# A change to a kernel

A Trainium2 kernel in Tile for eight cores. Each change is traced through the code before it is run; then its result is given, and at the end why.

## The inputs

From the reference program:

~~~python
kernel_name = 'mk_seq_postln_d1_jaxref_r8_92af12'
~~~

The reference program's inputs, by name, type and shape, before any split over the cores:

~~~text
L0_attn_x: bfloat16 [8, 1024, 128]
L0_attn_gamma: bfloat16 [128]
L0_attn_beta: bfloat16 [128]
L0_attn_f_in_w: bfloat16 [512, 128]
L0_attn_f_conv_w: bfloat16 [256, 1, 4]
L0_attn_f_conv_b: bfloat16 [256]
L0_attn_f_xproj_w: bfloat16 [40, 256]
L0_attn_f_dt_w: bfloat16 [256, 8]
L0_attn_f_dt_b: bfloat16 [256]
L0_attn_f_A_log: bfloat16 [256, 16]
L0_attn_f_D: bfloat16 [256]
L0_attn_f_out_w: bfloat16 [128, 256]
L0_attn_b_in_w: bfloat16 [512, 128]
L0_attn_b_conv_w: bfloat16 [256, 1, 4]
L0_attn_b_conv_b: bfloat16 [256]
L0_attn_b_xproj_w: bfloat16 [40, 256]
L0_attn_b_dt_w: bfloat16 [256, 8]
L0_attn_b_dt_b: bfloat16 [256]
L0_attn_b_A_log: bfloat16 [256, 16]
L0_attn_b_D: bfloat16 [256]
L0_attn_b_out_w: bfloat16 [128, 256]
L0_ffn_Wg: bfloat16 [128, 8]
L0_ffn_bg: bfloat16 [8]
L0_ffn_W0: bfloat16 [8, 128, 512]
L0_ffn_b0: bfloat16 [8, 512]
L0_ffn_W1: bfloat16 [8, 128, 512]
L0_ffn_b1: bfloat16 [8, 512]
L0_ffn_W2: bfloat16 [8, 512, 128]
L0_ffn_b2: bfloat16 [8, 128]
~~~

## The kernel

This version passes the check below. Lines that stand in the diff are not repeated here, as marked.

~~~python
import concourse.bass as bass
import concourse.tile as tile
from concourse import mybir
F32 = mybir.dt.float32
FR = mybir.dt.float32r
BF = mybir.dt.bfloat16
HF = mybir.dt.float16
ACT = mybir.ActivationFunctionType
ALU = mybir.AluOpType
AX = mybir.AxisListType
EPS = 1e-5
T = 1024
K = 512
def input_shard_spec():
    return {"L0_attn_x": (("core_a", "core_b", "hbm"), None, None)}
def kernel(tc, ins, outs):
    nc = tc.nc
    out = outs[0]
    x = ins["L0_attn_x"]
    dirs = ("f", "b")
    def P_(d, name):
        return ins["L0_attn_%s_%s" % (d, name)]
# ... lines 23 to 30 stand in the diff
        nc.sync.dma_start(out=X[0][:], in_=xv[0])
        inw, cw, xpw, dtw, alog, outw, vec, rows = {}, {}, {}, {}, {}, {}, {}, {}
        vlist = {"f": [("gamma", ins["L0_attn_gamma"][:].rearrange("(h p) -> h p", h=1), 1),
                       ("beta", ins["L0_attn_beta"][:].rearrange("(h p) -> h p", h=1), 1)],
                 "b": [("b0", ins["L0_ffn_b0"][:].rearrange("e (c p) -> (e c) p", p=128), 32),
                       ("b1", ins["L0_ffn_b1"][:].rearrange("e (c p) -> (e c) p", p=128), 32)]}
        for d in dirs:
            for nm in ("conv_b", "dt_b", "D"):
                vlist[d].append((d + nm, P_(d, nm)[:].rearrange("(h p) -> h p", h=2), 2))
            NV = sum(n for _, _, n in vlist[d])
            vec[d] = cp.tile([NV, 128], BF, name="vec" + d)
            r0 = 0
            for nm, ap, n in vlist[d]:
                rows[nm] = (d, r0)
                r0 += n
        qs_ = {"f": (nc.scalar, nc.sync), "b": (nc.sync, nc.sync)}
        for d in dirs:
            e0, e1 = qs_[d]
            inw[d] = cp.tile([128, 4, 128], BF, name="inw" + d)
            e0.dma_start(out=inw[d][:], in_=P_(d, "in_w")[:, :].rearrange("(c p) k -> p c k", p=128))
            cw[d] = cp.tile([128, 2, 4], BF, name="cw" + d)
            e1.dma_start(out=cw[d][:], in_=P_(d, "conv_w")[:, 0, :].rearrange("(h p) j -> p h j", p=128))
            for i, (nm, ap, n) in enumerate(vlist[d]):
                r0 = rows[nm][1]
                (e0, e1)[i % 2].dma_start(out=vec[d][r0:r0 + n, :], in_=ap)
            if d == "f":
                nc.sync.dma_start(out=X[1][:], in_=xv[1])
            xpw[d] = cp.tile([40, 256], BF, name="xpw" + d)
            e1.dma_start(out=xpw[d][:], in_=P_(d, "xproj_w")[:, :])
            dtw[d] = cp.tile([128, 2, 8], BF, name="dtw" + d)
            e0.dma_start(out=dtw[d][:], in_=P_(d, "dt_w")[:, :].rearrange("(h p) r -> p h r", p=128))
            alog[d] = cp.tile([128, 2, 16], BF, name="alog" + d)
            e1.dma_start(out=alog[d][:], in_=P_(d, "A_log")[:, :].rearrange("(h p) n -> p h n", p=128))
            outw[d] = cp.tile([128, 256], BF, name="outw" + d)
            e1.dma_start(out=outw[d][:], in_=P_(d, "out_w")[:, :])
        Wg = cp.tile([128, 8], BF, name="Wg")
        nc.sync.dma_start(out=Wg[:], in_=ins["L0_ffn_Wg"][:, :])
        bg = cp.tile([1, 8], BF, name="bg")
        nc.sync.dma_start(out=bg[:], in_=ins["L0_ffn_bg"][:].rearrange("(o e) -> o e", o=1))
        b2 = cp.tile([8, 128], BF, name="b2")
        nc.sync.dma_start(out=b2[:], in_=ins["L0_ffn_b2"][:, :])
        W0 = cp.tile([128, 8, 512], BF, name="W0")
        W1 = cp.tile([128, 8, 512], BF, name="W1")
        W2 = cp.tile([128, 8, 4, 128], BF, name="W2")
        ones = cp.tile([128, 128], BF, name="ones")
        nc.vector.memset(ones[:], 1.0)
        mhalf = cp.tile([128, 8], F32, name="mhalf")
        nc.vector.memset(mhalf[:], -0.5)
        ident = cp.tile([128, 128], BF, name="ident")
        nc.gpsimd.affine_select(out=ident[:], in_=ones[:], pattern=[[-1, 128]], compare_op=ALU.is_equal,
                                fill=0.0, base=0, channel_multiplier=1)
        identr = cp.tile([128, 128], FR, name="identr")
        nc.vector.tensor_copy(out=identr[:], in_=ident[:])
        ident32 = cp.tile([128, 128], F32, name="ident32")
        nc.vector.tensor_copy(out=ident32[:], in_=ident[:])
        xhi = cp.tile([128, T + 6], HF, name="xhi")
        xlo = cp.tile([128, T + 6], HF, name="xlo")
        for t in (xhi, xlo):
            nc.gpsimd.memset(t[:, 0:3], 0.0)
            nc.gpsimd.memset(t[:, T + 3:T + 6], 0.0)
        r = cp.tile([128, 8, 128], F32, name="r")
        vecT, aneg, dgD, outwT, chi, clo, zwT, xpT, dtT, hst = {}, {}, {}, {}, {}, {}, {}, {}, {}, {}
        c_dram = {(d, q): dp.tile([16, K], F32, name="cd%s%d" % (d, q)) for d in dirs for q in range(2)}
        u32, sz, dt, duT, BT = {}, {}, {}, {}, {}
        def col(nm, i=0):
            d, r0 = rows[nm]
            return vecT[d][:, r0 + i:r0 + i + 1]
        scan_ctx = tc.sbuf_pool(name="scan", bufs=2)
        wp = scan_ctx.__enter__()
        def weights(d):
            vps = pp.tile([128, vec[d].shape[0]], BF, name="vps", **MM)
            n = vec[d].shape[0]
            nc.tensor.transpose(vps[:], vec[d][:], ident[0:n, 0:n])
# ... lines 104 to 112 stand in the diff
                                        in1=cw[d][:, h, :].unsqueeze(2).to_broadcast([128, 4, 128]), op=ALU.mult)
                ps = pp.tile([128, 512], F32, name="psw", **MM)
                nc.tensor.matmul(ps[:], lhsT=inw[d][:, h, :], rhs=dg[:].rearrange("p a b -> p (a b)"), start=True, stop=True)
                nc.scalar.copy(out=chi[d][:, h, :, :].rearrange("p a b -> p (a b)"), in_=ps[:])
                nc.vector.tensor_tensor(out=clo[d][:, h, :, :].rearrange("p a b -> p (a b)"), in0=ps[:],
                                        in1=chi[d][:, h, :, :].rearrange("p a b -> p (a b)"), op=ALU.subtract)
                yield
            tz = pp.tile([128, 2, 128], BF, name="tz", **MM)
# ... lines 121 to 127 stand in the diff
                nc.tensor.transpose(tx[:, h, :], xpw[d][:, h * 128:(h + 1) * 128], ident[0:40, 0:40])
            nc.scalar.copy(out=xpT[d][:, :, 0:8], in_=tx[:, :, 0:8])
# ... lines 130 to 136 stand in the diff
            nc.vector.tensor_copy(out=dtT[d][:], in_=td[:])
            aneg[d] = cp.tile([128, 2, 16], F32, name="aneg" + d)
            nc.scalar.activation(out=aneg[d][:], in_=alog[d][:], func=ACT.Exp)
            nc.vector.tensor_scalar_mul(aneg[d][:], aneg[d][:], -1.0)
            dgD[d] = cp.tile([128, 2, 128], F32, name="dgD" + d)
            for h in range(2):
                nc.vector.tensor_scalar_mul(dgD[d][:, h, :], ident32[:], col(d + "D", h))
            outwT[d] = cp.tile([128, 2, 128], F32, name="owT" + d)
            to = pp.tile([128, 2, 128], BF, name="to", **MM)
            for h in range(2):
                nc.tensor.transpose(to[:, h, :], outw[d][:, h * 128:(h + 1) * 128], ident[:])
            nc.scalar.copy(out=outwT[d][:], in_=to[:])
            hst[d] = cp.tile([128, 16, 2], F32, name="hst" + d)
            yield
        def ln(q):
            st = wp.tile([128, 4, 6], F32, name="st")
            mv = wp.tile([128, 4, 2], F32, name="mv")
            for c in range(4):
                nc.vector.bn_stats(out=st[:, c, :], in_=X[q][:, c, :])
                nc.vector.bn_aggr(out=mv[:, c, :], in_=st[:, c, :])
            rstd = wp.tile([128, 4], F32, name="rstd")
            nc.vector.tensor_scalar_add(rstd[:], mv[:, :, 1], EPS)
            nc.gpsimd.tensor_tensor(out=rstd[:], in0=rstd[:], in1=mhalf[:, 0:4], op=ALU.pow)
            yield
            xh = wp.tile([128, 4, 128], F32, name="xh", bufs=1)
            for c in range(4):
                nc.vector.tensor_scalar(out=xh[:, c, :], in0=X[q][:, c, :], scalar1=mv[:, c, 0:1], scalar2=rstd[:, c:c + 1],
                                        op0=ALU.subtract, op1=ALU.mult)
            tp = pp.tile([128, 4, 128], F32, name="tp", **MM)
            for c in range(4):
                nc.tensor.transpose(tp[:, c, :], xh[:, c, :], ident32[:])
            yield
            sl = slice(3 + q * K, 3 + q * K + K)
            x32 = wp.tile([128, K], F32, name="x32", bufs=1)
            nc.scalar.activation(out=xhi[:, sl].rearrange("k (p c) -> k c p", c=4), in_=tp[:], func=ACT.Identity,
                                 scale=col("gamma"), bias=col("beta"))
            nc.vector.tensor_scalar(out=x32[:].rearrange("k (p c) -> k c p", c=4), in0=tp[:],
                                    scalar1=col("gamma"), scalar2=col("beta"), op0=ALU.mult, op1=ALU.add)
# ... lines 175 to 187 stand in the diff
                pu.append(ps)
                k = 0
                for j in range(4):
                    o = 3 + q * K + (j - 3 if d == "f" else 3 - j)
# ... lines 192 to 218 stand in the diff
                nc.scalar.activation(out=dt[key][:, h, :], in_=ps2[:], func=ACT.Softplus, bias=col(d + "dt_b", h))
            yield
# ... lines 221 to 230 stand in the diff
                for c in range(2):
# ... lines 232 to 242 stand in the diff
        next(l0)
        next(w)
        next(l0)
        next(w)
# ... lines 247 to 258 stand in the diff
            yield 3
            nc.sync.dma_start(out=W1[:], in_=ins["L0_ffn_W1"][:, :, :].rearrange("e p h -> p e h"))
            yield
            nc.sync.dma_start(out=W0[:], in_=ins["L0_ffn_W0"][:, :, :].rearrange("e p h -> p e h"))
# ... lines 263 to 268 stand in the diff
        yps = {}
        mt = {}
        cnt = [0]
        def diag(i):
            ph, np_ = pairs[i]
            key = phases[ph][0:2]
            n = np_ * 2
            Dg = wp.tile([128, 4, 128, 2], FR, name="Dg", bufs=3)
            if i % 5 in (1, 3):
                for j in range(2):
                    nc.gpsimd.affine_select(out=Dg[:, :, :, j], in_=BT[key][:, :, n + j:n + j + 1].to_broadcast([128, 4, 128]),
                                            pattern=[[0, 4], [-1, 128]], compare_op=ALU.is_equal, fill=0.0, base=0, channel_multiplier=1)
            else:
                for c in range(4):
                    for j in range(2):
                        nc.scalar.activation(out=Dg[:, c, :, j], in_=ident[:], func=ACT.Copy, scale=BT[key][:, c, n + j:n + j + 1])
            return Dg
        def qmm(i, h, Dg):
            key = phases[pairs[i][0]][0:2]
            Q = pp.tile([128, K, 2], F32, name="Q%d" % h, tag="Q%d" % h)
            for c in range(4):
                nc.tensor.matmul(Q[:, c * 128:(c + 1) * 128, :].rearrange("p t j -> p (t j)"), lhsT=duT[key][:, c, h * 128:(h + 1) * 128],
                                 rhs=Dg[:, c, :, :].rearrange("p t j -> p (t j)"), start=True, stop=True)
            return Q
        def ymm(i, j):
            ph, np_ = pairs[i]
            key = phases[ph][0:2]
            if np_ == 0 and j == 0:
                yps[ph] = [pp.tile([128, K], F32, name="y%d" % h, tag="y%d" % h) for h in range(2)]
                for h in range(2):
                    nc.tensor.matmul(yps[ph][h][:], lhsT=dgD[key[0]][:, h, :], rhs=u32[key][:, h, :], start=True, stop=False)
            for h in range(2):
                nc.tensor.matmul(yps[ph][h][:], lhsT=identr[:], rhs=mt[(i, j)][:, h, :], start=False, stop=(np_ == 7 and j == 1))
# ... lines 302 to 308 stand in the diff
            d, q = phases[ph][0:2]
            po = pp.tile([128, 4, 128], F32, name="po", **MM)
            ygv = ygs[ph][:].rearrange("k h (p c) -> k h c p", c=4)
            for c in range(4):
                for h in range(2):
# ... lines 314 to 327 stand in the diff
            key = phases[ph][0:2]
            Cbs[g] = wp.tile([128, 4, K], F32, name="Cb", bufs=2)
            nc.sync.dma_start(out=Cbs[g][:], in_=c_dram[key][np_ * 2:np_ * 2 + 4, :].unsqueeze(0).to_broadcast([128, 4, K]))
        LAG = 2
        NP = len(pairs)
        gen = background()
        marks = [0]
        quota = 0.0
        def pump(n):
            for _ in range(n):
                v = next(gen, None)
                if v is not None:
                    marks[0] = v
        ms = tc.manual_schedule()
# ... lines 342 to 500 stand in the diff
~~~

## The check

Each version is built for the chip and then run in the instruction-level simulator with its race detector on. The run must end, and the outputs must be finite and agree with the reference within bounds. A version can fail by a data race, a semaphore race, a deadlock, NaN or inf, wrong values, a read of memory that it has not written, or a refusal by the build. The simulator fills memory that was never written with NaN and refuses most reads of bytes that still belong to an earlier tile. Tile gives a tile its slot at its first write; tiles of one tag take their slots in the order in which the code first writes them, while other ready work may be reordered; a deadlock over slots is found when the kernel is built. The race detector takes semaphore waits and drains, with what follows from them, as order. Queue order serves between TensorE's matmuls and transposes, except in the row-tile case below; on another engine it does not order a compute instruction's write after an earlier compute instruction's read, whatever the distance. It also counts as data races, when nothing orders them, two engines on one PSUM bank and 32-partition quadrant, reads included; two matmuls from different row tiles of one tiling mode into one bank and quadrant; and two Pool instructions in which different Q7 cores both read or both write the same 16 partitions, the cores being counted from each operand's start partition. A wait on an engine's compute instruction covers its earlier compute instructions. Most reads of SBUF or PSUM bytes last written under another tensor's name are refused, padding included.

## Change 1, to the kernel above

~~~diff
--- before.py
+++ after.py
@@ -23,8 +23,9 @@
     with (
         tc.sbuf_pool(name="const", bufs=1) as cp,
         tc.tile_pool(name="dram", bufs=1, space=bass.MemoryType.DRAM) as dp,
-        tc.psum_pool(name="ps", bufs=1) as pp,
     ):
+        ps_ctx = tc.psum_pool(name="ps", bufs=1)
+        pp = ps_ctx.__enter__()
         MM = dict(tag="mm", bufs=2)
         X = [cp.tile([128, 4, 128], BF, name="X%d" % q) for q in range(2)]
         xv = x[0].rearrange("(q p c) d -> q p c d", p=128, c=4)
@@ -104,9 +105,9 @@
             vecT[d] = cp.tile([128, n], F32, name="vecT" + d)
             nc.vector.tensor_copy(out=vecT[d][:], in_=vps[:])
             yield
-            chi[d] = wp.tile([128, 2, 4, 128], HF, name="chi", bufs=1)
-            clo[d] = wp.tile([128, 2, 4, 128], BF, name="clo", bufs=1)
-            zwT[d] = wp.tile([128, 2, 128], BF, name="zwT", bufs=1)
+            chi[d] = wp.tile([128, 2, 4, 128], HF, name="chi", bufs=2)
+            clo[d] = wp.tile([128, 2, 4, 128], BF, name="clo", bufs=2)
+            zwT[d] = wp.tile([128, 2, 128], BF, name="zwT", bufs=2)
             for h in range(2):
                 dg = wp.tile([128, 4, 128], BF, name="dg")
                 nc.vector.tensor_tensor(out=dg[:], in0=ident[:].unsqueeze(1).to_broadcast([128, 4, 128]),
@@ -121,7 +122,7 @@
             for h in range(2):
                 nc.tensor.transpose(tz[:, h, :], inw[d][:, 2 + h, :], ident[:])
             nc.scalar.copy(out=zwT[d][:], in_=tz[:])
-            xpT[d] = wp.tile([128, 2, 96], F32, name="xpT", bufs=1)
+            xpT[d] = wp.tile([128, 2, 96], F32, name="xpT", bufs=2)
             nc.gpsimd.memset(xpT[d][:], 0.0)
             tx = pp.tile([128, 2, 40], BF, name="tx", **MM)
             for h in range(2):
@@ -130,7 +131,7 @@
             nc.scalar.copy(out=xpT[d][:, :, 32:96].rearrange("p h (a b) -> p h a b", a=2)[:, :, :, 0:16],
                            in_=tx[:, :, 8:40].rearrange("p h (a b) -> p h a b", a=2))
             yield
-            dtT[d] = wp.tile([8, 2, 128], FR, name="dtT", bufs=1)
+            dtT[d] = wp.tile([8, 2, 128], FR, name="dtT", bufs=2)
             td = pp.tile([8, 2, 128], BF, name="td", **MM)
             for h in range(2):
                 nc.tensor.transpose(td[:, h, :], dtw[d][:, h, :], ident[:])
@@ -175,13 +176,26 @@
             nc.vector.tensor_sub(out=xlo[:, sl], in0=x32[:], in1=xhi[:, sl])
             nc.gpsimd.tensor_scalar_mul(r[:, q * 4:q * 4 + 4, :], X[q][:], 2.0)
             yield
-        def stage(d, q):
+        def stage(d, q, bg=True):
             key = (d, q)
             u32[key] = wp.tile([128, 2, K], F32, name="u32", bufs=3)
             sz[key] = wp.tile([128, 2, K], F32, name="sz", bufs=3)
             dt[key] = wp.tile([128, 2, K], F32, name="dt", bufs=3)
             duT[key] = wp.tile([128, 4, 256], FR, name="duT", bufs=3)
             BT[key] = wp.tile([128, 4, 16], F32, name="BT", bufs=3)
+            def zmm():
+                pz = []
+                for h in range(2):
+                    ps2 = pp.tile([128, 512], F32, name="psz", **MM)
+                    pz.append(ps2)
+                    for k, xt in enumerate((xhi, xlo)):
+                        nc.tensor.matmul(ps2[:], lhsT=zwT[d][:, h, :], rhs=xt[:, 3 + q * K:3 + q * K + K], start=(k == 0), stop=(k == 1))
+                return pz
+            if bg:
+                pz = zmm()
+                for h in range(2):
+                    nc.scalar.copy(out=sz[key][:, h, :], in_=pz[h][:])
+                yield
             pu = []
             for h in range(2):
                 ps = pp.tile([128, 512], F32, name="psu", **MM)
@@ -192,27 +206,30 @@
                     for wt, xt in ((chi, xhi), (chi, xlo), (clo, xhi)):
                         nc.tensor.matmul(ps[:], lhsT=wt[d][:, h, j, :], rhs=xt[:, o:o + K], start=(k == 0), stop=(k == 11))
                         k += 1
-                    if j == 1:
-                        yield
-                yield
+                        if k == 6:
+                            yield
+                if h == 0:
+                    yield
             for h in range(2):
                 nc.scalar.activation(out=u32[key][:, h, :], in_=pu[h][:], func=ACT.Silu, bias=col(d + "conv_b", h))
-            for h in range(2):
-                ps2 = pp.tile([128, 512], F32, name="psz", **MM)
-                for k, xt in enumerate((xhi, xlo)):
-                    nc.tensor.matmul(ps2[:], lhsT=zwT[d][:, h, :], rhs=xt[:, 3 + q * K:3 + q * K + K], start=(k == 0), stop=(k == 1))
-                nc.scalar.activation(out=sz[key][:, h, :], in_=ps2[:], func=ACT.Silu)
+            if bg:
+                nc.scalar.activation(out=sz[key][:], in_=sz[key][:], func=ACT.Silu)
+            else:
+                pz = zmm()
+                for h in range(2):
+                    nc.scalar.activation(out=sz[key][:, h, :], in_=pz[h][:], func=ACT.Silu)
             yield
             ps = pp.tile([96, K], F32, name="psx", **MM)
             for h in range(2):
                 nc.tensor.matmul(ps[:], lhsT=xpT[d][:, h, :], rhs=u32[key][:, h, :], start=(h == 0), stop=(h == 1))
-            xr = wp.tile([8, K], FR, name="xr", bufs=1)
-            nc.vector.tensor_copy(out=xr[:], in_=ps[0:8, :])
-            bc = wp.tile([96, K], F32, name="bc", bufs=1)
+                if h == 0:
+                    yield
+            xr = wp.tile([8, K], FR, name="xr", tag="xh", bufs=1)
+            nc.scalar.copy(out=xr[:], in_=ps[0:8, :])
+            bc = wp.tile([96, K], F32, name="bc", tag="x32", bufs=1)
             nc.scalar.copy(out=bc[:], in_=ps[:])
             nc.sync.dma_start(out=c_dram[key][:], in_=bc[64:80, :])
             yield
-            pd = []
             for h in range(2):
                 ps2 = pp.tile([128, K], F32, name="psd", **MM)
                 nc.tensor.matmul(ps2[:], lhsT=dtT[d][:, h, :], rhs=xr[:], start=True, stop=True)
@@ -221,10 +238,10 @@
             pb = pp.tile([128, 4, 16], F32, name="pb", **MM)
             for c in range(4):
                 nc.tensor.transpose(pb[:, c, :], bc[32:48, c * 128:(c + 1) * 128], ident32[32:48, 32:48])
+            du = wp.tile([128, 2, K], FR, name="du", bufs=1)
+            for h in range(2):
+                nc.vector.tensor_mul(out=du[:, h, :], in0=dt[key][:, h, :], in1=u32[key][:, h, :])
             nc.vector.tensor_copy(out=BT[key][:], in_=pb[:])
-            du = wp.tile([128, 2, K], FR, name="du", bufs=1)
-            for h in range(2):
-                nc.vector.tensor_mul(out=du[:, h, :], in0=dt[key][:, h, :], in1=u32[key][:, h, :])
             yield
             for c2 in range(2):
                 pt = pp.tile([128, 2, 256], F32, name="pt", **MM)
@@ -232,11 +249,88 @@
                     for h in range(2):
                         t0 = (c2 * 2 + c) * 128
                         nc.tensor.matmul(pt[:, c, h * 128:(h + 1) * 128], lhsT=du[:, h, t0:t0 + 128], rhs=identr[:], start=True, stop=True)
-                nc.vector.tensor_copy(out=duT[key][:, c2 * 2:c2 * 2 + 2, :], in_=pt[:])
+                nc.scalar.copy(out=duT[key][:, c2 * 2:c2 * 2 + 2, :], in_=pt[:])
             yield
         def run(g):
             for _ in g:
                 pass
+        def norm(wp, src, dst, n, tag):
+            st = wp.tile([128, n, 6], F32, name="st" + tag)
+            mv = wp.tile([128, n, 2], F32, name="mv" + tag)
+            for c in range(n):
+                nc.vector.bn_stats(out=st[:, c, :], in_=src[:, c, :])
+            for c in range(n):
+                nc.vector.bn_aggr(out=mv[:, c, :], in_=st[:, c, :])
+            rs = wp.tile([128, n], F32, name="rs" + tag)
+            nc.vector.tensor_scalar_add(rs[:], mv[:, :, 1], EPS)
+            nc.gpsimd.tensor_tensor(out=rs[:], in0=rs[:], in1=mhalf[:, 0:n], op=ALU.pow)
+            yield
+            for c in range(n):
+                nc.vector.tensor_scalar(out=dst[:, c, :], in0=src[:, c, :], scalar1=mv[:, c, 0:1], scalar2=rs[:, c:c + 1],
+                                        op0=ALU.subtract, op1=ALU.mult)
+        Wg32 = cp.tile([128, 8], F32, name="Wg32")
+        nc.vector.tensor_copy(out=Wg32[:], in_=Wg[:])
+        bg32 = cp.tile([1, 8], F32, name="bg32")
+        nc.vector.tensor_copy(out=bg32[:], in_=bg[:])
+        one32 = cp.tile([1, 128], F32, name="one32")
+        nc.vector.memset(one32[:], 1.0)
+        xTs, wgts, accs = {}, {}, {}
+        GP = [pp, MM]
+        def gating(th, gp):
+            ps_, MM_ = GP
+            c0 = th * 4
+            x1 = gp.tile([128, 4, 128], F32, name="x1%d" % th)
+            yield from norm(gp, r[:, c0:c0 + 4, :], x1, 4, "a%d" % th)
+            yield
+            tp = ps_.tile([128, 4, 128], F32, name="tp1", **MM_)
+            for c in range(4):
+                nc.tensor.transpose(tp[:, c, :], x1[:, c, :], ident32[:])
+            xT32 = gp.tile([128, 4, 128], F32, name="xT32%d" % th)
+            nc.scalar.copy(out=xT32[:], in_=tp[:])
+            xT = xTs[th] = gp.tile([128, 4, 128], HF, name="xT%d" % th)
+            nc.scalar.copy(out=xT[:], in_=tp[:])
+            yield
+            lg = ps_.tile([128, 4, 8], F32, name="lg", **MM_)
+            for c in range(4):
+                nc.tensor.matmul(lg[:, c, :], lhsT=xT32[:, c, :], rhs=Wg32[:], start=True, stop=False)
+                nc.tensor.matmul(lg[:, c, :], lhsT=one32[:], rhs=bg32[:], start=False, stop=True)
+            ls = gp.tile([128, 4, 8], F32, name="ls%d" % th)
+            nc.scalar.copy(out=ls[:], in_=lg[:])
+            yield
+            mx = gp.tile([128, 4, 8], F32, name="mx%d" % th)
+            rep = gp.tile([128, 4, 8], F32, name="rep%d" % th)
+            for c in range(4):
+                nc.vector.max(out=mx[:, c, :], in_=ls[:, c, :])
+            e1 = gp.tile([128, 4, 8], F32, name="e1%d" % th)
+            nc.vector.tensor_tensor(out=e1[:], in0=ls[:], in1=mx[:, :, 0:1].to_broadcast([128, 4, 8]), op=ALU.subtract)
+            nc.scalar.activation(out=e1[:], in_=e1[:], func=ACT.Exp)
+            nc.vector.memset(mx[:, :, 2:8], 3.0e38)
+            for c in range(4):
+                nc.vector.match_replace(out=rep[:, c, :], in_to_replace=mx[:, c, :], in_values=ls[:, c, :], imm_value=-3.0e38)
+            nc.vector.tensor_tensor(out=rep[:], in0=rep[:], in1=ls[:], op=ALU.not_equal)
+            yield
+            nc.vector.tensor_mul(out=e1[:], in0=e1[:], in1=rep[:])
+            sm = gp.tile([128, 4], F32, name="sm%d" % th)
+            nc.vector.reduce_sum(out=sm[:], in_=e1[:], axis=AX.X)
+            nc.vector.reciprocal(out=sm[:], in_=sm[:])
+            wgt = wgts[th] = gp.tile([128, 4, 8], F32, name="wgt%d" % th)
+            nc.vector.tensor_tensor(out=wgt[:], in0=e1[:], in1=sm[:].unsqueeze(2).to_broadcast([128, 4, 8]), op=ALU.mult)
+            wb = gp.tile([128, 4, 8], BF, name="wb%d" % th)
+            nc.vector.tensor_copy(out=wb[:], in_=wgt[:])
+            yield
+            tw = ps_.tile([8, 4, 128], BF, name="tw", **MM_)
+            for c in range(4):
+                nc.tensor.transpose(tw[:, c, :], wb[:, c, :], ident[:])
+            wT = gp.tile([8, 4, 128], BF, name="wT%d" % th)
+            nc.scalar.copy(out=wT[:], in_=tw[:])
+            yield
+            pb = ps_.tile([128, 4, 128], F32, name="pb", **MM_)
+            for c in range(4):
+                nc.tensor.matmul(pb[:, c, :], lhsT=wT[:, c, :], rhs=b2[:], start=True, stop=True)
+            yield
+            acc = accs[th] = gp.tile([128, 4, 128], F32, name="acc%d" % th)
+            nc.vector.tensor_tensor(out=acc[:], in0=pb[:], in1=x1[:], op=ALU.add)
+            yield
         w = weights("f")
         next(w)
         l0 = ln(0)
@@ -247,12 +341,12 @@
         next(l0)
         run(w)
         run(l0)
-        run(stage("f", 0))
+        run(stage("f", 0, False))
+        run(ln(1))
+        run(weights("b"))
         def background():
-            yield from ln(1)
             yield from stage("f", 1)
             yield 1
-            yield from weights("b")
             yield from stage("b", 1)
             yield 2
             yield from stage("b", 0)
@@ -263,6 +357,8 @@
             yield
             nc.sync.dma_start(out=W2[:], in_=ins["L0_ffn_W2"][:, :, :].rearrange("e (c p) k -> p e c k", p=128))
             yield
+            yield from gating(1, cp)
+            yield 4
         phases = [("f", 0, True), ("f", 1, False), ("b", 1, True), ("b", 0, False)]
         pairs = [(ph, np_) for ph in range(4) for np_ in range(8)]
         state = {}
@@ -302,7 +398,7 @@
         ygs = {}
         def finish_y(ph):
             key = phases[ph][0:2]
-            yg = ygs[ph] = wp.tile([128, 2, K], F32, name="yg", bufs=1)
+            yg = ygs[ph] = wp.tile([128, 2, K], F32, name="yg", tag="du", bufs=1)
             for h in range(2):
                 nc.vector.tensor_tensor(out=yg[:, h, :], in0=yps[ph][h][:], in1=sz[key][:, h, :], op=ALU.mult)
         def finish_o(ph):
@@ -314,14 +410,13 @@
                     nc.tensor.matmul(po[:, c, :], lhsT=ygv[:, h, c, :], rhs=outwT[d][:, h, :], start=(h == 0), stop=(h == 1))
             nc.vector.tensor_tensor(out=r[:, q * 4:q * 4 + 4, :], in0=po[:], in1=r[:, q * 4:q * 4 + 4, :], op=ALU.add)
         As = {}
-        def exps(i):
+        def exps(i, h):
             ph, np_ = pairs[i]
             d, q = key = phases[ph][0:2]
-            for h in range(2):
-                for j in range(2):
-                    n = np_ * 2 + j
-                    a = As[(i, h, j)] = wp.tile([128, K], F32, name="a", bufs=8)
-                    nc.scalar.activation(out=a[:], in_=dt[key][:, h, :], func=ACT.Exp, scale=aneg[d][:, h, n:n + 1])
+            for j in range(2):
+                n = np_ * 2 + j
+                a = As[(i, h, j)] = wp.tile([128, K], F32, name="a", bufs=8)
+                nc.scalar.activation(out=a[:], in_=dt[key][:, h, :], func=ACT.Exp, scale=aneg[d][:, h, n:n + 1])
         Cbs = {}
         def cload(g):
             ph, np_ = pairs[g * 2]
@@ -342,159 +437,100 @@
         ms.__enter__()
         cload(0)
         Dgs = {0: diag(0)}
-        exps(0)
+        exps(0, 0)
+        exps(0, 1)
         Dgs[1] = diag(1)
-        rates = [2.3] * 8 + [1.7] * 8 + [1.4] * 16
         for i in range(NP + LAG + 1):
+            if i < NP and i % 2 == 0 and i // 2 + 1 < NP // 2:
+                need = pairs[i + 2][0]
+                while marks[0] < need:
+                    pump(1)
+                cload(i // 2 + 1)
             if i < NP:
                 ph, np_ = pairs[i]
                 d, q, first = phases[ph]
-                if i % 2 == 0 and i // 2 + 1 < NP // 2:
-                    need = pairs[i + 2][0]
-                    while marks[0] < need:
-                        pump(1)
-                    cload(i // 2 + 1)
-                Qs = [qmm(i, 0, Dgs[i]), None]
-            if LAG <= i < NP + LAG:
-                ymm(i - LAG, 0)
-            if i < NP:
-                Qs[1] = qmm(i, 1, Dgs[i])
                 Hs = [wp.tile([128, 2, K], F32, name="H", bufs=4) for j in range(2)]
-                for h in range(2):
+            for h in range(2):
+                if i < NP:
+                    Q = qmm(i, h, Dgs[i])
                     for j in range(2):
                         n = np_ * 2 + j
                         a = As[(i, h, j)]
                         init = 0.0 if first else hst[d][:, n, h:h + 1]
                         H = Hs[j]
                         if d == "f":
-                            nc.vector.tensor_tensor_scan(out=H[:, h, :], data0=a[:], data1=Qs[h][:, :, j], initial=init, op0=ALU.mult, op1=ALU.add)
+                            nc.vector.tensor_tensor_scan(out=H[:, h, :], data0=a[:], data1=Q[:, :, j], initial=init, op0=ALU.mult, op1=ALU.add)
                         else:
-                            nc.vector.tensor_tensor_scan(out=H[:, h, ::-1], data0=a[:, ::-1], data1=Qs[h][:, ::-1, j], initial=init, op0=ALU.mult, op1=ALU.add)
+                            nc.vector.tensor_tensor_scan(out=H[:, h, ::-1], data0=a[:, ::-1], data1=Q[:, ::-1, j], initial=init, op0=ALU.mult, op1=ALU.add)
+                if LAG <= i < NP + LAG:
+                    ymm(i - LAG, h)
                 if i + 1 < NP:
-                    exps(i + 1)
-                if i + 2 < NP:
-                    Dgs[i + 2] = diag(i + 2)
-                for j in range(2):
-                    n = np_ * 2 + j
-                    H = Hs[j]
-                    if first:
-                        e = K - 1 if d == "f" else 0
-                        nc.scalar.copy(out=hst[d][:, n, :], in_=H[:, :, e])
-                    m = wp.tile([128, 2, K], FR, name="m", bufs=5)
-                    eng = nc.vector if cnt[0] % 16 == 15 else nc.gpsimd
-                    cnt[0] += 1
-                    eng.tensor_tensor(out=m[:], in0=H[:], in1=Cbs[i // 2][:, n % 4, :].unsqueeze(1).to_broadcast([128, 2, K]), op=ALU.mult)
-                    mt[(i, j)] = m
-            if LAG <= i < NP + LAG:
-                ymm(i - LAG, 1)
-            if i - LAG - 1 >= 0 and pairs[i - LAG - 1][1] == 7:
-                finish_o(pairs[i - LAG - 1][0])
-            if LAG <= i < NP + LAG and pairs[i - LAG][1] == 7:
-                finish_y(pairs[i - LAG][0])
-            if i < NP:
-                quota += rates[i]
-                pump(int(quota))
-                quota -= int(quota)
+                    exps(i + 1, h)
+                if h == 1:
+                    if i + 2 < NP:
+                        Dgs[i + 2] = diag(i + 2)
+                    if i < NP:
+                        for j in range(2):
+                            n = np_ * 2 + j
+                            H = Hs[j]
+                            if first:
+                                e = K - 1 if d == "f" else 0
+                                nc.scalar.copy(out=hst[d][:, n, :], in_=H[:, :, e])
+                            m = wp.tile([128, 2, K], FR, name="m", bufs=5)
+                            eng = nc.vector if cnt[0] % 16 == 15 else nc.gpsimd
+                            cnt[0] += 1
+                            eng.tensor_tensor(out=m[:], in0=H[:], in1=Cbs[i // 2][:, n % 4, :].unsqueeze(1).to_broadcast([128, 2, K]), op=ALU.mult)
+                            mt[(i, j)] = m
+                    if i - LAG - 1 >= 0 and pairs[i - LAG - 1][1] == 7:
+                        finish_o(pairs[i - LAG - 1][0])
+                    if LAG <= i < NP + LAG and pairs[i - LAG][1] == 7:
+                        finish_y(pairs[i - LAG][0])
+                if i < NP:
+                    pump(1)
+        pump(100)
         ms.__exit__(None, None, None)
         scan_ctx.__exit__(None, None, None)
-        Wg32 = cp.tile([128, 8], F32, name="Wg32")
-        nc.vector.tensor_copy(out=Wg32[:], in_=Wg[:])
-        bg32 = cp.tile([1, 8], F32, name="bg32")
-        nc.vector.tensor_copy(out=bg32[:], in_=bg[:])
-        one32 = cp.tile([1, 128], F32, name="one32")
-        nc.vector.memset(one32[:], 1.0)
-        def norm(wp, src, dst, n, tag):
-            st = wp.tile([128, n, 6], F32, name="st" + tag)
-            mv = wp.tile([128, n, 2], F32, name="mv" + tag)
-            for c in range(n):
-                nc.vector.bn_stats(out=st[:, c, :], in_=src[:, c, :])
-                nc.vector.bn_aggr(out=mv[:, c, :], in_=st[:, c, :])
-            rs = wp.tile([128, n], F32, name="rs" + tag)
-            nc.vector.tensor_scalar_add(rs[:], mv[:, :, 1], EPS)
-            nc.gpsimd.tensor_tensor(out=rs[:], in0=rs[:], in1=mhalf[:, 0:n], op=ALU.pow)
-            for c in range(n):
-                nc.vector.tensor_scalar(out=dst[:, c, :], in0=src[:, c, :], scalar1=mv[:, c, 0:1], scalar2=rs[:, c:c + 1],
-                                        op0=ALU.subtract, op1=ALU.mult)
-        with tc.sbuf_pool(name="moe", bufs=2) as wp:
+        ps_ctx.__exit__(None, None, None)
+        with tc.sbuf_pool(name="moe", bufs=2) as wp, tc.psum_pool(name="ps2", bufs=1) as p2:
+            GP[:] = [p2, dict(tag="pg", bufs=3)]
             every = [wp.tile([128, 8, 4, 128], BF, name="every%d" % th, bufs=1) for th in range(2)]
             mine = [wp.tile([128, 4, 128], BF, name="mine%d" % th, bufs=1) for th in range(2)]
-            xTs, wgts, accs = {}, {}, {}
+            ov = out[:, :, :].rearrange("r (q p c) d -> q p r c d", p=128, c=4)
+            k = 0
             for th in (1, 0):
-                c0 = th * 4
-                x1 = wp.tile([128, 4, 128], F32, name="x1")
-                norm(wp, r[:, c0:c0 + 4, :], x1, 4, "a")
-                tp = pp.tile([128, 4, 128], F32, name="tp1", **MM)
-                for c in range(4):
-                    nc.tensor.transpose(tp[:, c, :], x1[:, c, :], ident32[:])
-                xT32 = wp.tile([128, 4, 128], F32, name="xT32")
-                nc.vector.tensor_copy(out=xT32[:], in_=tp[:])
-                xT = wp.tile([128, 4, 128], HF, name="xT")
-                nc.scalar.copy(out=xT[:], in_=tp[:])
-                xTs[th] = xT
-                lg = pp.tile([128, 4, 8], F32, name="lg", **MM)
-                for c in range(4):
-                    nc.tensor.matmul(lg[:, c, :], lhsT=xT32[:, c, :], rhs=Wg32[:], start=True, stop=False)
-                    nc.tensor.matmul(lg[:, c, :], lhsT=one32[:], rhs=bg32[:], start=False, stop=True)
-                ls = wp.tile([128, 4, 8], F32, name="ls")
-                nc.vector.tensor_copy(out=ls[:], in_=lg[:])
-                mx = wp.tile([128, 4, 8], F32, name="mx")
-                rep = wp.tile([128, 4, 8], F32, name="rep")
-                for c in range(4):
-                    nc.vector.max(out=mx[:, c, :], in_=ls[:, c, :])
-                nc.vector.memset(mx[:, :, 2:8], 3.0e38)
-                for c in range(4):
-                    nc.vector.match_replace(out=rep[:, c, :], in_to_replace=mx[:, c, :], in_values=ls[:, c, :], imm_value=-3.0e38)
-                nc.vector.tensor_tensor(out=rep[:], in0=rep[:], in1=ls[:], op=ALU.not_equal)
-                e1 = wp.tile([128, 4, 8], F32, name="e1")
-                nc.vector.tensor_tensor(out=e1[:], in0=ls[:], in1=mx[:, :, 0:1].to_broadcast([128, 4, 8]), op=ALU.subtract)
-                nc.scalar.activation(out=e1[:], in_=e1[:], func=ACT.Exp)
-                nc.vector.tensor_mul(out=e1[:], in0=e1[:], in1=rep[:])
-                sm = wp.tile([128, 4], F32, name="sm")
-                nc.vector.reduce_sum(out=sm[:], in_=e1[:], axis=AX.X)
-                nc.vector.reciprocal(out=sm[:], in_=sm[:])
-                wgt = wp.tile([128, 4, 8], F32, name="wgt")
-                wgts[th] = wgt
-                nc.vector.tensor_tensor(out=wgt[:], in0=e1[:], in1=sm[:].unsqueeze(2).to_broadcast([128, 4, 8]), op=ALU.mult)
-                wb = wp.tile([128, 4, 8], BF, name="wb")
-                nc.vector.tensor_copy(out=wb[:], in_=wgt[:])
-                tw = pp.tile([8, 4, 128], BF, name="tw", **MM)
-                for c in range(4):
-                    nc.tensor.transpose(tw[:, c, :], wb[:, c, :], ident[:])
-                wT = wp.tile([8, 4, 128], BF, name="wT")
-                nc.vector.tensor_copy(out=wT[:], in_=tw[:])
-                pb = pp.tile([128, 4, 128], F32, name="pb", **MM)
-                for c in range(4):
-                    nc.tensor.matmul(pb[:, c, :], lhsT=wT[:, c, :], rhs=b2[:], start=True, stop=True)
-                acc = wp.tile([128, 4, 128], F32, name="acc")
-                accs[th] = acc
-                nc.vector.tensor_tensor(out=acc[:], in0=pb[:], in1=x1[:], op=ALU.add)
-            for th in (1, 0):
+                if th == 0:
+                    run(gating(0, wp))
                 xr = xTs[th][:].rearrange("p c k -> p (c k)")
                 acc, wgt = accs[th], wgts[th]
                 for e in range(8):
                     hg = wp.tile([128, 4, 512], HF, name="hg", bufs=3)
                     for c in range(4):
-                        pg = pp.tile([128, 512], F32, name="pg", tag="Q%d" % (c % 2))
-                        ph = pp.tile([128, 512], F32, name="ph", **MM)
+                        pg = p2.tile([128, 512], F32, name="pg", tag="pg", bufs=3)
+                        ph = p2.tile([128, 512], F32, name="ph", tag="ph", bufs=3)
                         nc.tensor.matmul(pg[:], lhsT=W1[:, e, c * 128:(c + 1) * 128], rhs=xr, start=True, stop=True)
                         nc.tensor.matmul(ph[:], lhsT=W0[:, e, c * 128:(c + 1) * 128], rhs=xr, start=True, stop=True)
                         sg = wp.tile([128, 512], HF, name="sg", bufs=4)
                         nc.scalar.activation(out=sg[:], in_=pg[:], func=ACT.Silu, bias=col("b1", e * 4 + c))
-                        nc.vector.scalar_tensor_tensor(out=hg[:, c, :], in0=ph[:], scalar=col("b0", e * 4 + c), in1=sg[:],
-                                                       op0=ALU.add, op1=ALU.mult)
-                    py = pp.tile([128, 4, 128], F32, name="py", tag="y%d" % (e % 2))
+                        if k % 3 == 2:
+                            hb = wp.tile([128, 512], HF, name="hb", bufs=3)
+                            nc.scalar.activation(out=hb[:], in_=ph[:], func=ACT.Identity, bias=col("b0", e * 4 + c))
+                            nc.gpsimd.tensor_tensor(out=hg[:, c, :], in0=hb[:], in1=sg[:], op=ALU.mult)
+                        else:
+                            nc.vector.scalar_tensor_tensor(out=hg[:, c, :], in0=ph[:], scalar=col("b0", e * 4 + c), in1=sg[:],
+                                                           op0=ALU.add, op1=ALU.mult)
+                        k += 1
+                    py = p2.tile([128, 4, 128], F32, name="py", tag="py", bufs=2)
                     for t in range(4):
                         for c in range(4):
                             nc.tensor.matmul(py[:, t, :], lhsT=hg[:, c, t * 128:(t + 1) * 128], rhs=W2[:, e, c, :],
                                              start=(c == 0), stop=(c == 3))
-                    for t in range(4):
-                        nc.vector.scalar_tensor_tensor(out=acc[:, t, :], in0=py[:, t, :], scalar=wgt[:, t, e:e + 1],
-                                                       in1=acc[:, t, :], op0=ALU.mult, op1=ALU.add)
-                norm(wp, acc[:], mine[th], 4, "b")
+                    ty = wp.tile([128, 4, 128], F32, name="ty", bufs=3)
+                    nc.vector.tensor_tensor(out=ty[:], in0=py[:], in1=wgt[:, :, e:e + 1].to_broadcast([128, 4, 128]), op=ALU.mult)
+                    (nc.vector if e == 7 else nc.gpsimd).tensor_tensor(out=acc[:], in0=acc[:], in1=ty[:], op=ALU.add)
+                run(norm(wp, acc[:], mine[th], 4, "b"))
                 with tc.collective(replica_groups=[list(range(8))], shared_outs=[every[th][:]], sems=1) as cc:
                     (recv,) = cc.sems
                     cc.remote_dma_broadcast_einops(every[th][:], mine[th][:], remote_sem=recv, repeat="R p c k -> S p R c k")
                     cc.wait_inc(recv, 16, acquire=[every[th][:]])
-                ov = out[:, :, :].rearrange("r (q p c) d -> q p r c d", p=128, c=4)
                 for rr in range(8):
                     (nc.sync, nc.scalar)[rr % 2].dma_start(out=ov[th][:, rr, :, :], in_=every[th][:, rr, :, :])
~~~

### Trace

1. The hunks, in order.
 - PSUM pool `ps` is entered by hand.
 - `chi`, `clo`, `zwT`, `xpT`, `dtT` get bufs=2.
 - `stage` gains `bg`. The z matmuls move to the front (`psz`, tag mm, bufs=2), and yields are moved or added.
 - `xr` takes tag xh, `bc` takes tag x32, both bufs=1. `du` is written before `BT`. The `pt` copies go to ScalarE.
 - `norm` becomes a generator, and `gating` is new, using tag mm or pg.
 - `ln(1)` and `weights("b")` leave `background()`; `gating(1, cp)` joins it.
 - `yg` moves to tag du, bufs=1.
 - `exps` works per h. The main loop becomes a loop over h with `pump(1)` per half step in place of `rates`.
 - The MoE part gets its own PSUM pool `ps2` with tags pg, ph and py, GpSimd products, and `ty`.

2. bufs=2 weights. `chi["f"]` and `chi["b"]` are live together, because `run(weights("b"))` now precedes `stage("f", 1)`. Two slots hold both, and likewise for `clo`, `zwT`, `xpT` and `dtT`. Closed by `bufs=2`.

3. PSUM space. `ps` holds mm×2, Q0 and Q1 at 4 KiB each (`[128, K, 2]` F32, two banks), and y0 and y1: 2+4+2 = 8 banks. In the tail, pg×3 + ph×3 + py×2 = 8 banks, after `ps_ctx.__exit__`. Both fit.

4. `xr` and `bc` in borrowed slots. `xh` is last read by the `tp` transposes and `x32` by `tensor_sub`. Both belong to `ln`, and both `ln` runs end before any background stage. In `run(stage("f", 0, False))` followed by `run(ln(1))`, `xh` waits for the `psd` matmuls that read `xr`, which are written earlier. Nothing points forward.

5. New operands. GpSimd multiplies `hb` and `sg` and adds `ty` to `acc`, all in SBUF. The PSUM tiles `ph` and `py` are read only by ScalarE and VectorE. `match_replace` still has SBUF inputs. No GpSimd operand lies in PSUM, which the Trainium skill's PSUM page forbids.

6. Yields of one background stage, needed to place shared slots in time:
 - y1 after the `sz` copies;
 - y2 at `if k == 6:` for h=0 (k restarts at 0 for each h);
 - y3 at `if h == 0:`;
 - y4 at k == 6 for h=1;
 - y5 after the Silu of `u32` and `sz`;
 - y6 between the two `psx` matmuls;
 - y7 after the `c_dram` DMA;
 - y8 after Softplus;
 - y9 after `pb`, `du` and `BT`;
 - y10 after both `pt` tiles.
 That makes ten. Pumps 1 to 10 run `stage("f", 1)`, pump 11 returns mark 1, pumps 12 to 21 run `stage("b", 1)`, and pump 22 returns mark 2.

7. Pump schedule. Each i < 32 pumps twice, once per h, so trip i makes pumps 2i+1 and 2i+2. Does the `while marks[0] < need` loop add any before i=10? At i=6, `pairs[8][0]` is 1; 12 pumps have run and mark 1 came at pump 11. At i=8 and i=10 the need is still 1. None are added. So i=9 makes pumps 19 and 20, and i=10 makes pumps 21 and 22.

8. Tag du, bufs=1, around the end of phase 0. Pair 7 is the last of that phase.
 - `finish_y(0)` runs when `pairs[i - LAG][1] == 7`, i=9, in the `if h == 1:` block, before that half's pump. It writes `yg` into the only du slot.
 - Pump 20 follows in the same half and goes from y8 to y9: `pb`, then `du = wp.tile([128, 2, K], FR, name="du", bufs=1)` and its `tensor_mul`. The new `du` needs the slot that `yg` holds.
 - Pump 21, at i=10 h=0, runs the `pt` matmuls with `lhsT=du[...]`.
 - `finish_o(0)`, the only reader of `yg`, runs at i=10 h=1 (`i - LAG - 1` = 7), after pump 21.
 Is the name shared? `du` has no tag argument, so its tag is its name, and `yg` is given `tag="du"`. One slot serves both.

9. Can some reordering bring `finish_o(0)` forward past `pt`? Its matmuls write `po`, tag mm, and `pt` is also tag mm. Tiles of one tag are first written in code order, so both `pt` tiles are first written before `po`. The chain is therefore: `du` write waits for the release of `yg`; that waits for the `po` matmuls reading `ygv`; `po` may be first written only after `pt`; `pt` waits for `du`. It closes on itself. Keeping TensorE in written order gives the same cycle: the `pt` matmuls stand before the `po` matmuls and need `du`. With bufs=1 there is no second slot. Previously `yg` had its own slot, so this edge is new.

10. Does the first stage escape? In `stage("f", 1)` `du` is written at pump 9 and read at pump 10, both in i=4, before any `yg` exists. That one closes. `stage("b", 0)` spans pumps 23 to 32: `du` at pump 31 and `pt` at pump 32, both in i=15. `yg` of phase 1 comes at i=17, after `pt` has read `du`. That also closes, so the cycle arises only at i=9 and i=10.

11. `gating(1, cp)`. After mark 3 at pump 33, the W1, W0 and W2 pumps are 34 to 36, so gating begins at pump 37, i=18 h=0. It reads `r[:, 4:8, :]`. Phases 1 and 2 add to those columns in `finish_o`, at i=18 h=1 and at i=26 h=1. `norm` takes its statistics before both additions, and no line delays it. This would make x1 wrong for the second half of the sequence, if the run got that far.

12. Ranking. The slot cycle of steps 8 and 9 follows from code order alone and is met when slots are assigned, at build. The premature read of `r` would show only in output values. The forecast is a deadlock over the du slot between `yg`, `du`, `pt` and `po`, with wrong values behind it.

Verdict before the run: it deadlocks (chance of passing: 3 in 100).

### Result

The version deadlocked.

~~~text
concourse.bass_interp.DeadlockException: Deadlock detected!
Tile du_980 (needed by I-981, InstTensorTensor from kernel.py::243) is waiting for a slot of tag 'du' (without tag= or offset=, a tile's tag is its name) of pool 'scan' (bufs=1); all of that tag's slots are held by yg_972.
Tile Cb_1108 (needed by I-1109, InstDMACopy from kernel.py::425) is waiting for a slot of tag 'Cb' (without tag= or offset=, a tile's tag is its name) of pool 'scan' (bufs=2); all of that tag's slots are held by Cb_880, Cb_984.
If the tiles on a line above must be live at the same time, raise bufs= for their tag or give some of them another tag.
Core 0, ins I-982, InstTensorTensor from kernel.py::243 deadlocked waiting for instruction I-981, InstTensorTensor from kernel.py::243 to start in instruction I-982
Core 0, ins I-983, InstTensorCopy from kernel.py::244 deadlocked waiting for instruction I-982, InstTensorTensor from kernel.py::243 to start in instruction I-983
Core 0, ins I-993, InstTensorScalarPtr from kernel.py::462 deadlocked waiting for instruction I-983, InstTensorCopy from kernel.py::244 to start in instruction I-993
Core 0, ins I-994, InstTensorScalarPtr from kernel.py::462 deadlocked waiting for instruction I-993, InstTensorScalarPtr from kernel.py::462 to start in instruction I-994
Core 0, ins I-1006, InstMatmult from kernel.py::251 deadlocked waiting for instruction I-981, InstTensorTensor from kernel.py::243 to complete in instruction I-1006
Core 0, ins I-1007, InstMatmult from kernel.py::251 deadlocked waiting for instruction I-982, InstTensorTensor from kernel.py::243 to complete in instruction I-1007
Core 0, ins I-1007, InstMatmult from kernel.py::251 deadlocked waiting for instruction I-1006, InstMatmult from kernel.py::251 to start in instruction I-1007
Core 0, ins I-1008, InstMatmult from kernel.py::251 deadlocked waiting for instruction I-1007, InstMatmult from kernel.py::251 to start in instruction I-1008
[cut]
~~~

## Trying a fix

Steps 8 and 9 found it: yg_972 holds the one du slot that du_980 needs for I-981, and finish_o(0) comes too late. A repair must part them; tag H fits in size and order. Step 11 leaves the early read of r, which needs a gate.

~~~diff
--- before.py
+++ after.py
@@ -358,4 +358,6 @@
             nc.sync.dma_start(out=W2[:], in_=ins["L0_ffn_W2"][:, :, :].rearrange("e (c p) k -> p e c k", p=128))
             yield
+            while 2 not in rdone:
+                yield
             yield from gating(1, cp)
             yield 4
@@ -397,7 +399,8 @@
                 nc.tensor.matmul(yps[ph][h][:], lhsT=identr[:], rhs=mt[(i, j)][:, h, :], start=False, stop=(np_ == 7 and j == 1))
         ygs = {}
+        rdone = set()
         def finish_y(ph):
             key = phases[ph][0:2]
-            yg = ygs[ph] = wp.tile([128, 2, K], F32, name="yg", tag="du", bufs=1)
+            yg = ygs[ph] = wp.tile([128, 2, K], F32, name="yg", tag="H", bufs=4)
             for h in range(2):
                 nc.vector.tensor_tensor(out=yg[:, h, :], in0=yps[ph][h][:], in1=sz[key][:, h, :], op=ALU.mult)
@@ -410,4 +413,5 @@
                     nc.tensor.matmul(po[:, c, :], lhsT=ygv[:, h, c, :], rhs=outwT[d][:, h, :], start=(h == 0), stop=(h == 1))
             nc.vector.tensor_tensor(out=r[:, q * 4:q * 4 + 4, :], in0=po[:], in1=r[:, q * 4:q * 4 + 4, :], op=ALU.add)
+            rdone.add(ph)
         As = {}
         def exps(i, h):
~~~

In tag H, yg takes the slot of a product input from trip 8 and is read before trip 11 needs it, so every wait points back. No space is added, where a separate 4 KiB slot would likely overrun SBUF. Gating now starts at pump 54, after finish_o(2), and its last mark comes at pump 63. The remaining risk is a fault in the tail or in the PSUM handover that the deadlock hid. Chance of passing: 80 in 100.

The patched version passed the check.

The pass confirms that `yg` in tag H removes the slot cycle and that no other fault fails this check; the patched version was not run on a chip. It cures both faults. It gives up one of the four H slots while each `yg` lives, and the early start of gating, moved from pump 37 to 54. No run tested the gate alone, nor whether a separate slot would overrun SBUF.

## Why change 1 failed

The deciding rule is that tiles of one tag are first written in the order in which the code writes them, here into the single slot that `bufs=1` leaves the tag `du`; the order comes from the check's text. Before the change `yg` had a tag of its own, so `du` never waited for it.

The second fault has its own rule: Tile orders a read only after the writes that stand before it in the code. A read of `r` traced before `finish_o(1)` and `finish_o(2)` gets the old sums, with no race. Gating after the scan had protected it.

On a chip. The build stops while the instructions are being ordered, so no program exists and nothing reaches a chip.

The trace in hindsight. The forecast was right. Steps 8 and 9 decided it, on the counts of steps 6 and 7: a background stage makes ten yields, mark 1 falls on pump 11 and mark 2 on pump 22.

Step 11's second fault stands by the code, but no run shows it: the failing build stopped first, and the patched version already holds gating back with `while 2 not in rdone:` until `finish_o(2)` has run at i=26, h=1. The failed run settles the slot cycle only.

To carry over. When a tile is moved onto another tile's single-slot tag, list first writes and last readers of both in code order, with interleaved generator pumps counted out, and check that no new first write falls between the old tile's write and its last reader if that reader must follow the new write or anything that waits for it. When work is moved into such a generator, count its first read against the last write of its inputs as well.
